# A change to a kernel

A Trainium2 kernel in raw Bass. Each change is traced through the code before it is run; then its result is given, and at the end why.

## The inputs

From the reference program:

~~~python
kernel_name = 'mk_gnn_preln_d1_gnn_r32_da4fb7'
~~~

The reference program's inputs, by name, type and shape:

~~~text
x: float32 [50000, 160]
src: int32 [50000]
dst: int32 [50000]
edge_attr_32: float32 [50000, 32]
node_vec1: float32 [50000, 1]
L0_gnn_W1: float32 [64, 8, 64]
L0_gnn_W2: float32 [32, 8, 64]
L0_gnn_W3: float32 [64, 8, 32]
L0_gnn_W4: float32 [32, 8, 32]
L0_gnn_Wm: float32 [160, 160]
L0_gnn_bm: float32 [160]
L0_gnn_Wu: float32 [320, 160]
L0_gnn_bu: float32 [160]
~~~

## The kernel

This version passes the check below. Parts that the changes do not touch are left out, as marked.

~~~python
import concourse.bass as bass
from concourse import mybir
from contextlib import ExitStack
F32 = mybir.dt.float32
BF16 = mybir.dt.bfloat16
I32 = mybir.dt.int32
ALU = mybir.AluOpType
ACT = mybir.ActivationFunctionType
N = 50000
S0, V0 = 64, 32
D = S0 + 3 * V0
EB = 8
DE = EB + 3 * EB
EPS = 1e-5
P = 128
G = 4
T = -(-N // (P * G)) * G
NB = T // G
NPAD = P * T
# ... lines 20 to 44 stand in the diff
        self.slot = u % RING
        self.par = u % 2
        self.turn = i * (UNROLL // RING) + u // RING
def after(k, n):
# ... lines 49 to 64 stand in the diff
        def sb(name, shape, dt):
            return ctx.enter_context(nc.sbuf_tensor(name, shape, dt))
        def sem(name):
            return ctx.enter_context(nc.semaphore(name))
        h_dram = nc.dram_tensor("h_dram", (NPAD, D), F32, kind="Internal").ap()
        et_dram = nc.dram_tensor("et_dram", (NB * 3 * DE, W), BF16, kind="Internal").ap()
        ident = sb("ident", [P, P], F32)
# ... lines 72 to 81 stand in the diff
        wma = sb("wma", [P, D], F32)
        wmb = sb("wmb", [P, D], F32)
        wmta = sb("wmta", [P, 2, P], F32)
        wmtb = sb("wmtb", [P, 2, P], F32)
        wub = sb("wub", [P, 2, D], F32)
        wfa = sb("wfa", [P, D], F32)
        wfb = sb("wfb", [P, D], F32)
        wta = sb("wta", [P, D], F32)
        wtb = sb("wtb", [P, D], F32)
        perm_a = sb("perm_a", [P, D], F32)
        perm_b = sb("perm_b", [V0, D], F32)
        src_i = sb("src_i", [P, NB, G], I32)
        dst_i = sb("dst_i", [P, NB, G], I32)
        part_i = sb("part_i", [P, 2, NB, G], I32)
        src_f = sb("src_f", [P, NB, 2, G], F32)
        src_b = sb("src_b", [P, NB, 2, G], BF16)
        prod = sb("prod", [P, 2, PRODUCTS, W], F32)
        prod_flat = prod[:, :, :, :].rearrange("p a b c -> p (a b c)")
# ... lines 100 to 106 stand in the diff
        er_s = sb("er_s", [P, 2, G, DE], F32)
        et_w = sb("et_w", [3 * DE, RING, W], BF16)
# ... lines 109 to 112 left out
        eps = sb("eps", [P, 1], F32)
        hta = sb("hta", [P, 2, W], F32)
        htb = sb("htb", [P, 2, W], F32)
# ... lines 116 to 121 stand in the diff
        count = sb("count", [P, G], F32)
        shift = sb("shift", [P, G], F32)
        row_f = sb("row_f", [P, 2, G], F32)
        m_s = sb("m_s", [P, G, D], F32)
        dd_s = sb("dd_s", [P, 2, G, D], F32)
        dst_slot = sb("dst_slot", [P, 2, G], I32)
        srcf_slot = sb("srcf_slot", [P, 2, 2, G], F32)
# ... lines 129 to 142 stand in the diff
        s_passed = sem("pool_waits_passed")
        s_passed_v = sem("vector_waits_passed")
# ... lines 145 to 151 left out
        s_h = sem("node_relu")
        s_ht_ps = sem("node_transposed")
        s_ht = sem("node_transposed_copied")
        s_base_ps = sem("node_product")
        s_base = sem("node_base")
        s_split = sem("edge_split_chain")
        s_ep = sem("edge_split")
        s_et_ps = sem("edge_transposed")
        s_et = sem("edge_transposed_copied")
# ... lines 161 to 165 left out
        s_mslot = sem("src_slots_ready")
        s_gath = [sem(f"h_gathered{q}") for q in range(2)]
# ... lines 168 to 173 stand in the diff
        s_md = sem("messages_in_psum")
# ... lines 175 to 179 left out
        def rows(ap, p0, p1, width, g):
            return ap.rearrange("(p t) c -> p (t c)", t=T)[p0:p1, bass.ds(g * (G * width), G * width)]
        x_head = x[0:(P - 1) * T, :]
        e_head = e[0:(P - 1) * T, :]
        def tail_rows(ap, width, g):
            return ap[(P - 1) * T:N, :].rearrange("(p t) c -> p (t c)", p=1)[:, bass.ds(g * (G * width), G * width)]
        N_WLOAD = [0]
# ... lines 187 to 200 stand in the diff
                    sp.dma_start(d[0:SPLIT, :], rows(head, 0, SPLIT, width, g)).then_inc(s[q], 16)
                    sp.dma_start(d[SPLIT:P - 1, :], rows(head, SPLIT, P - 1, width, g)).then_inc(s[q], 16)
                    if full:
                        sp.dma_start(d[P - 1:P, :], tail_rows(whole, width, g)).then_inc(s[q], 16)
                    else:
                        sp.sem_inc(s[q], 16)
            def store(g, q):
                sp.wait_ge(s_h, g + 1)
                sp.dma_start(rows(h_dram, 0, P, D, g), h_s[:, q].rearrange("p g c -> p (g c)")).then_inc(s_hst[q], 16)
                sp.wait_ge(s_et, g + 1)
                sp.dma_start(et_dram[bass.ds(g * (3 * DE), 3 * DE), :], et_w[:, q, :]).then_inc(s_est[q], 16)
                sp.wait_ge(s_base, g + 1)
                sp.dma_start(rows(out, 0, P, D, g), base_s[:, q].rearrange("p g c -> p (g c)")).then_inc(s_bst[q], 16)
            AHEAD = RING - 1
# ... lines 215 to 223 stand in the diff
                    node_block(i * RING + (q + 1), (q + 1) % RING, True)
            for g in range(43, 50):
                node_block(g, g % RING, g + AHEAD < B_FULL)
            with sp.Fori(7, 13) as i:
                for q in range(RING):
                    node_block(i * RING + (q + 1), (q + 1) % RING, False)
            for g in range(NB - AHEAD, NB):
                store(g, g % RING)
            for q in range(RING):
# ... lines 233 to 245 stand in the diff
            pool.memset(ident_b[:, :], 0.0).then_inc(s_const, 1)
            pool.memset(pick[:, :], 0.0).then_inc(s_const, 1)
            pool.memset(sum_b[:, :], 0.0).then_inc(s_const, 1)
            pool.memset(upto[:, :], 1.0).then_inc(s_const, 1)
            pool.iota(dump_row[:, :], [[0, 1]], base=DUMP, channel_multiplier=1,
                      allow_small_or_imprecise_dtypes=True).then_inc(s_const, 1)
            pool.wait_ge(s_const, 6)
            for m in (ident, ident_b):
                pool.affine_select(out=m[:, :], in_=m[:, :], compare_op=ALU.not_equal, fill=1.0, base=0,
                                   pattern=[[-1, P]], channel_multiplier=1).then_inc(s_const, 1)
            pool.affine_select(out=upto[:, :], in_=upto[:, :], compare_op=ALU.is_ge, fill=0.0, base=0,
                               pattern=[[-1, P]], channel_multiplier=1).then_inc(s_const, 1)
            for n in range(3):
                pool.affine_select(out=pick[:, :], in_=pick[:, :], compare_op=ALU.not_equal, fill=1.0, base=-DE * n,
                                   pattern=[[-1, DE]], channel_multiplier=1).then_inc(s_const, 1)
                pool.wait_ge(s_const, 10 + n)
            for n in range(4):
                pool.affine_select(out=sum_b[:, :], in_=sum_b[:, :], compare_op=ALU.not_equal, fill=1.0, base=-V0 * n,
                                   pattern=[[-1, V0]], channel_multiplier=1).then_inc(s_const, 1)
                pool.wait_ge(s_const, 13 + n)
            def wait(s, value):
                pool.wait_ge(s, value)
                pool.sem_inc(s_passed, 1)
            def split(b):
# ... lines 270 to 272 left out
                wait(s_e[b.slot], (b.turn + 1) * 48)
                if after(b.g, 2):
                    wait(s_et_ps, b.g - 1)
                part, rest, e_in = ep_s[:, b.par], er_s[:, b.par], e_s[:, b.slot]
                link(pool.tensor_copy(part[:, :, 0, :], e_in), 1)
                link(pool.tensor_tensor(rest, e_in, part[:, :, 0, :], ALU.subtract), 2)
# ... lines 279 to 285 stand in the diff
                    in_offset=bass.IndirectOffsetOnAxis(ap=dst_slot[:, q, t:t + 1], axis=0),
                ).then_inc(s_gath[q], 16)
            def scatter(k, q, t):
                if t in (0, 2):
                    wait(s_mdc, k * 4 + 3 + t // 2)
                if after(k, 1) or t > 0:
# ... lines 292 to 296 left out
            for q in range(RING):
                pool.wait_ge(s_hst[q], 16 * (NB // RING))
# ... lines 299 to 302 left out
            for q in range(RING):
                pool.wait_ge(s_bst[q], 16 * (NB // RING))
            def edge_block(k, q, with_gather=True):
                if with_gather:
                    wait(s_aux, k * AUX + 2)
                    wait(s_dslot, k + 3)
                if after(k, 2):
                    wait(s_rows, k - 1)
                for t in range(G):
                    if with_gather:
                        gather(k + 2, q, t)
                    if after(k, 2):
                        scatter(k - 2, q, t)
            for k in range(4):
                edge_block(k, k % 2)
            with pool.Fori(2, NB // 2 - 1) as i:
                for q in range(2):
                    edge_block(i * 2 + q, q)
            for k in range(NB - 2, NB + 2):
                edge_block(k, k % 2, with_gather=False)
# ... lines 323 to 357 stand in the diff
                    act.wait_ge(s_rstd, b.g - 1)
                nc.scalar.activation(std[:, b.par, :], mv[:, b.par, :, 1], ACT.Sqrt, bias=eps[:, 0:1],
                                     scale=1.0).then_inc(s_std, 1)
            def relu(b):
                act.wait_ge(s_z, b.g + 1)
                if after(b.g, RING):
                    act.wait_ge(s_hst[b.slot], b.turn * 16)
                nc.scalar.activation(h_s[:, b.slot, :, 0:S0], z_s[:, b.par, :, 0:S0], ACT.Relu)
                nc.scalar.activation(h_s[:, b.slot, :, S0:D].rearrange("p g (i c) -> p g i c", i=3),
                                     z_s[:, b.par, :, S0:D].rearrange("p g (c i) -> p g i c", i=3),
                                     ACT.Relu).then_inc(s_h, 1)
            def copy_transposed(b):
                act.wait_ge(s_ht_ps, b.g + 1)
                if after(b.g, 2):
                    act.wait_ge(s_base_ps, b.g - 1)
                nc.scalar.activation(hta[:, b.par, :], ps[:, b.par, :], ACT.Copy)
                nc.scalar.activation(htb[0:V0, b.par, :], ps[0:V0, 2, :], ACT.Copy).then_inc(s_ht, 1)
                act.wait_ge(s_et_ps, b.g + 1)
# ... lines 376 to 383 stand in the diff
            def slot_src(k, q):
                nc.scalar.activation(srcf_slot[:, q].rearrange("p a g -> p (a g)"),
# ... lines 386 to 406 stand in the diff
                    act.wait_ge(s_scat, (k - 1) * (G * 16))
                j = n % 2
                dest = m_s[:, 2 * j:2 * j + 2, :] if n < 2 else dd_s[:, q, 2 * j:2 * j + 2, :]
                nc.scalar.activation(dest, ps[:, 7, 0:2 * D].rearrange("p (a b) -> p a b", a=2), ACT.Copy).then_inc(s_mdc, 1)
            def copy_tp(k):
                act.wait_ge(s_contr, k + 1)
                if after(k, 1):
                    act.wait_ge(s_md, (k - 1) * 4 + 2)
# ... lines 415 to 421 stand in the diff
                    copy_tp(k - 1)
                if nxt:
                    if prev:
                        act.wait_ge(s_same, k)
                    slot_src(k + 1, o)
# ... lines 427 to 508 stand in the diff
                    last = v.bn_stats(out=stats[:, b.par, t, :], in_=x_s[:, b.slot, t, :])
# ... lines 510 to 512 left out
                for t in range(G):
                    last = v.bn_aggr(out=mv[:, b.par, t, :], in_=stats[:, b.par, t, :])
                last.then_inc(s_var, 1)
            def normalise(b):
                dve.wait_ge(s_std, b.g + 1)
                v.reciprocal(rstd[:, b.par, :], std[:, b.par, :]).then_inc(s_rstd, 1)
                dve.wait_ge(s_rstd, b.g + 1)
                if after(b.g, 2):
                    dve.wait_ge(s_h, b.g - 1)
# ... lines 522 to 525 left out
            def add_base(b):
                dve.wait_ge(s_base_ps, b.g + 1)
                if after(b.g, RING):
                    dve.wait_ge(s_bst[b.slot], b.turn * 16)
                for j in range(2):
                    last = v.tensor_tensor(base_s[:, b.slot, 2 * j:2 * j + 2, :],
# ... lines 532 to 553 stand in the diff
                                    pair, ALU.mult)
                    last = v.tensor_tensor(prod[:, q, f + 2:f + 4, :], op[:, Y3:Y3 + 2, :], pair, ALU.mult)
                last.then_inc(s_prod, 1)
            def owners(k, q):
                dve.wait_ge(s_rep, k * STEPS + OWNERS + 1)
                dve.wait_ge(s_mslot, k + 1)
# ... lines 560 to 566 stand in the diff
                dve.wait_ge(s_prod, k * STEPS + OWNERS + 1)
                v.scalar_tensor_tensor(out=shift[:, :], in0=count[:, :], scalar=1.5, in1=srcf_slot[:, q, 1, :],
                                       op0=ALU.is_gt, op1=ALU.mult).then_inc(s_shift, 1)
                dve.wait_ge(s_shift, k + 1)
                v.tensor_tensor(row_f[:, q, :], shift[:, :], srcf_slot[:, q, 0, :], ALU.add).then_inc(s_same, 1)
            def row_numbers(k, q):
                dve.wait_ge(s_same, k + 1)
# ... lines 574 to 598 stand in the diff
            last.then_inc(s_wt_ps, 1)
            pe.wait_ge(s_wt_sb, 1)
            for n in range(2):
                mm(ps[:, 2 + n, 0:D], wmta[:, n, :], wub[:, 0, :], start=True, stop=False)
# ... lines 603 to 637 stand in the diff
                if n == 0:
                    pe.wait_ge(s_gath[q], (c + 1) * (G * 16))
                    for t in range(G):
                        r = nc.tensor.transpose(ps[:, 6, P * t:P * (t + 1)], hg[:, q, t, 0:P], ident[:, :])
                elif n == 1:
# ... lines 643 to 649 stand in the diff
                    pe.wait_ge(s_etl[q], (c + 1) * 16)
                if u == OWNERS:
# ... lines 652 to 686 stand in the diff
                if u == EV2:
                    for j in range(2):
                        for i3 in range(3):
                            last = mm(tp_v[i3], sum_b[:, :], pr[:, FIRST[EV0 + i3] + 2 + j, :], start=False, stop=(j == 1))
                    last.then_inc(s_contr, 1)
            def messages(k, q, n):
                if n == 0:
                    pe.wait_ge(s_tp, k + 1)
                if n > 0 or after(k, 1):
                    pe.wait_ge(s_mdc, k * 4 + n)
                for t in (2 * (n % 2), 2 * (n % 2) + 1):
                    o = ps[:, 7, D * (t % 2):D * (t % 2 + 1)]
                    if n < 2:
                        mm(o, tpa[:, P * t:P * (t + 1)], wfa[:, :], start=True, stop=False)
                        last = mm(o, tpb[:, P * t:P * (t + 1)], wfb[:, :], start=False, stop=True)
# ... lines 702 to 721 stand in the diff
            edge_block(1, 1, 0)
            with pe.Fori(1, NB // 2 - 1) as i:
                for q in range(2):
                    edge_block(i * 2 + q, q, i)
# ... lines 726 to 731 stand in the diff
        "L0_gnn_bm", "L0_gnn_Wu", "L0_gnn_bu"]
# ... lines 733 to 746 left out
~~~

## The check

Each version is built for the chip and then run in the instruction-level simulator with its race detector on. The run must end, and the outputs must be finite and agree with the reference within bounds. A version can fail by a data race, a semaphore race, a deadlock, NaN or inf, wrong values, a read of memory that it has not written, or a refusal by the build. The simulator fills memory that was never written with NaN and refuses most reads of bytes that still belong to an earlier tile.

## Change 1, to the kernel above

~~~diff
--- before.py
+++ after.py
@@ -20,25 +20,24 @@
 TAIL = N - (P - 1) * T
 B_FULL = TAIL // G
 SPLIT = 112
-W = G * P
-DUMP = N
-assert TAIL % G == 0 and NPAD >= N + P
 RING = 7
 UNROLL = 2 * RING
 assert NB % UNROLL == 0
-STEPS = 7
-ES_A, ES_B, ES_C, OWNERS, EV0, EV1, EV2 = range(STEPS)
-REPS = {ES_A: (0, 1), ES_B: (2, 4), ES_C: (3, 5), EV0: (6, 7), EV1: (8, 9), EV2: (10, 11)}
-CHUNKS = {ES_A: 2, ES_B: 4, ES_C: 4, OWNERS: 0, EV0: 4, EV1: 4, EV2: 4}
+STEPS = 6
+ES0, ES1, OWNERS, EV0, EV1, EV2 = range(STEPS)
+REPS = {ES0: (0,), ES1: (1,), EV0: (2, 3), EV1: (4, 5), EV2: (6, 7)}
+CHUNKS = {ES0: 5, ES1: 5, OWNERS: 0, EV0: 4, EV1: 4, EV2: 4}
 FIRST = [sum(CHUNKS[v] for v in range(u)) for u in range(STEPS)]
 PRODUCTS = sum(CHUNKS.values())
-XS, XV, Y3 = 0, 1, 4
-OPERANDS = 6
-AUX_STEP = {0: 0, 4: 1, 5: 2, 6: 3}
-MD_STEP = {2: 0, 4: 1, 5: 2, 6: 3}
+XS, XV, Y3 = 0, 2, 5
+OPERANDS = 7
+BY_DMA = ((XS, 0), (XS + 1, V0), (XV, S0))
+AUX_STEP = {0: 0, 3: 1, 4: 2, 5: 3}
 AUX = 4
-def nothing(b):
-    pass
+MD_STEP = {1: (2, 3), 3: (1, 0), 4: (1, 1), 5: (1, 2)}
+W = G * P
+DUMP = N
+assert TAIL % G == 0 and NPAD >= N + P and S0 == 2 * V0 and P == 4 * V0
 class At:
     def __init__(self, i, u):
         self.g = i * UNROLL + u
@@ -49,16 +48,17 @@
     return not isinstance(k, int) or k >= n
 def pass_over_nodes(engine, *stages):
     for u in range(UNROLL):
-        for j, stage in enumerate(stages[:u + 1]):
-            stage(At(0, u - j))
+        for stage, lag in stages:
+            if u >= lag:
+                stage(At(0, u - lag))
     with engine.Fori(1, NB // UNROLL) as i:
         for u in range(UNROLL):
-            for j, stage in enumerate(stages):
-                stage(At(i, u - j))
-    for u in range(len(stages) - 1):
-        for j, stage in enumerate(stages):
-            if j > u:
-                stage(At(NB // UNROLL - 1, UNROLL + u - j))
+            for stage, lag in stages:
+                stage(At(i, u - lag))
+    for u in range(max(lag for _, lag in stages)):
+        for stage, lag in stages:
+            if u < lag:
+                stage(At(NB // UNROLL - 1, UNROLL + u - lag))
 def tp_message_passing(nc, x, src, dst, e, w1, w2, w3, w4, wm, bm, wu, bu, out):
     ctx = ExitStack()
     with ctx:
@@ -72,10 +72,10 @@
         ident_b = sb("ident_b", [P, P], BF16)
         upto = sb("upto", [P, P], F32)
         pick = sb("pick", [3 * DE, DE], BF16)
-        rep = sb("rep", [3 * DE, 12, P], BF16)
+        rep = sb("rep", [3 * DE, 8, P], BF16)
         sum_b = sb("sum_b", [P, V0], F32)
         dump_row = sb("dump_row", [P, 1], F32)
-        w1c = sb("w1c", [P, 4, S0], F32)
+        w1c = sb("w1c", [P, 2, 2, S0], F32)
         w2c = sb("w2c", [P, 2, S0], F32)
         w4c = sb("w4c", [P, 2, V0], F32)
         w3c = sb("w3c", [P, 2, P], F32)
@@ -100,7 +100,7 @@
         ring_cols = RING * G * D
         x_s, h_s = (prod_flat[:, n * ring_cols:(n + 1) * ring_cols].rearrange("p (r g d) -> p r g d", r=RING, g=G)
                     for n in range(2))
-        z_s = sb("z_s", [P, 2, G, D], F32)
+        z_s = prod_flat[:, 2 * ring_cols:2 * ring_cols + 2 * G * D].rearrange("p (q g d) -> p q g d", q=2, g=G)
         base_s = sb("base_s", [P, RING, G, D], F32)
         e_s = sb("e_s", [P, RING, G, DE], F32)
         ep_s = sb("ep_s", [P, 2, G, 3, DE], BF16)
@@ -116,6 +116,7 @@
         et = sb("et", [3 * DE, 2, W], BF16)
         hg = sb("hg", [P, 2, G, D], F32)
         operand = sb("operand", [P, 2, OPERANDS, W], F32)
+        ht_raw = sb("ht_raw", [P, W], F32)
         tpa = sb("tpa", [P, W], F32)
         tpb = sb("tpb", [P, W], F32)
         same = sb("same", [P, 2, G, P], F32)
@@ -129,14 +130,19 @@
         srcb_slot = sb("srcb_slot", [P, 2, 2, G], BF16)
         row_slot = sb("row_slot", [P, 2, G], I32)
         ps = ctx.enter_context(nc.psum_tensor("ps", [P, 8, W], F32))
-        def pair_of(q, u):
-            n = 2 * ((q * STEPS + u) % 2)
+        def pair_of(u):
+            n = 2 * (u % 2)
             return ps[:, n:n + 2, :]
         n_et = ps[0:3 * DE, 7, 0:W // 2].bitcast(BF16)
+        s_wuload = sem("node_weights_loaded")
         s_wload = sem("weights_loaded")
         s_iload = sem("indices_loaded")
         s_const = sem("pool_constants")
+        s_zero = sem("weights_zeroed")
+        s_pad = sem("indices_padded")
         s_prep = sem("vector_prep")
+        s_wt = sem("node_weights_ready")
+        s_scaled = sem("tensor_product_weights_ready")
         s_wt_ps = sem("weights_transposed")
         s_wt_sb = sem("weights_copied")
         s_tables = sem("tables_ready")
@@ -168,6 +174,7 @@
         s_rep = sem("edge_replicated")
         s_prod = sem("products_ready")
         s_contr = sem("products_contracted")
+        s_oper = [sem(f"operands_replicated{q}") for q in range(2)]
         s_aux = sem("aux_in_psum")
         s_auxc = sem("aux_copied")
         s_tp = sem("tensor_product_copied")
@@ -187,14 +194,6 @@
         block = ctx.enter_context(nc.Block())
         @block.sync
         def _(sp):
-            for table, flat in ((src_i, src), (dst_i, dst)):
-                if table is src_i:
-                    sp.wait_ge(s_prep, 2)
-                v = table[:, :, :].rearrange("p b g -> p (b g)")
-                head = flat[0:(P - 1) * T].rearrange("(p t) -> p t", t=T)
-                sp.dma_start(v[0:SPLIT, :], head[0:SPLIT, :]).then_inc(s_iload, 16)
-                sp.dma_start(v[SPLIT:P - 1, :], head[SPLIT:P - 1, :]).then_inc(s_iload, 16)
-                sp.dma_start(v[P - 1:P, 0:TAIL], flat[(P - 1) * T:N].rearrange("(p t) -> p t", p=1)).then_inc(s_iload, 16)
             def load(g, q, full):
                 for dst_t, head, whole, width, s in ((x_s, x_head, x, D, s_x), (e_s, e_head, e, DE, s_e)):
                     d = dst_t[:, q].rearrange("p g c -> p (g c)")
@@ -215,9 +214,16 @@
             def node_block(g, q, full):
                 load(g + AHEAD, (q + AHEAD) % RING, full)
                 store(g, q)
-            sp.wait_ge(s_prep, 4)
             for g in range(AHEAD):
                 load(g, g, True)
+            for table, flat in ((src_i, src), (dst_i, dst)):
+                if table is src_i:
+                    sp.wait_ge(s_pad, 1)
+                v = table[:, :, :].rearrange("p b g -> p (b g)")
+                head = flat[0:(P - 1) * T].rearrange("(p t) -> p t", t=T)
+                sp.dma_start(v[0:SPLIT, :], head[0:SPLIT, :]).then_inc(s_iload, 16)
+                sp.dma_start(v[SPLIT:P - 1, :], head[SPLIT:P - 1, :]).then_inc(s_iload, 16)
+                sp.dma_start(v[P - 1:P, 0:TAIL], flat[(P - 1) * T:N].rearrange("(p t) -> p t", p=1)).then_inc(s_iload, 16)
             node_block(0, 0, True)
             with sp.Fori(0, 6) as i:
                 for q in range(RING):
@@ -233,13 +239,24 @@
                 sp.wait_ge(s_est[q], 16 * (NB // RING))
             def load_et(k, q):
                 sp.dma_start(et[:, q, :], et_dram[bass.ds(k * (3 * DE), 3 * DE), :]).then_inc(s_etl[q], 16)
+            def replicate_operands(k, q):
+                sp.wait_ge(s_auxc, k * AUX + 1)
+                if after(k, 2):
+                    sp.wait_ge(s_prod, (k - 1) * STEPS)
+                for slot, row in BY_DMA:
+                    for r in range(4):
+                        sp.dma_start(operand[V0 * r:V0 * (r + 1), q, slot, :],
+                                     ht_raw[row:row + V0, :]).then_inc(s_oper[q], 16)
             load_et(0, 0)
             load_et(1, 1)
+            replicate_operands(0, 0)
+            replicate_operands(1, 1)
             with sp.Fori(1, NB // 2) as i:
                 for q in range(2):
                     k = i * 2 + q
                     sp.wait_ge(s_rep, (k - 2) * STEPS + STEPS)
                     load_et(k, q)
+                    replicate_operands(k, q)
         @block.gpsimd
         def _(pool):
             pool.memset(ident[:, :], 0.0).then_inc(s_const, 1)
@@ -279,7 +296,7 @@
                 link(pool.tensor_copy(part[:, :, 1, :], rest), 3)
                 link(pool.tensor_tensor(rest, rest, part[:, :, 1, :], ALU.subtract), 4)
                 pool.tensor_copy(part[:, :, 2, :], rest).then_inc(s_ep, 1)
-            pass_over_nodes(pool, split)
+            pass_over_nodes(pool, (split, 0))
             def gather(k, q, t):
                 pool.indirect_dma_start(
                     out=hg[:, q, t, :], out_offset=None, in_=h_dram,
@@ -323,35 +340,32 @@
             pool.wait_ge(s_scat, NB * G * 16)
         @block.scalar
         def _(act):
-            def ld(dst_ap, src_ap):
-                act.dma_start(dst_ap, src_ap).then_inc(s_wload, 16)
-                N_WLOAD[0] += 16
-            act.wait_ge(s_prep, 1)
-            for b in range(EB):
-                ld(w1c[S0 * (b % 2):S0 * (b % 2 + 1), b // 2, :], w1[:, b, :])
-                ld(w2c[V0 * (b % 4):V0 * (b % 4 + 1), b // 4, :], w2[:, b, :])
-                ld(w4c[V0 * (b % 4):V0 * (b % 4 + 1), b // 4, :], w4[:, b, :])
+            def ld(dst_ap, src_ap, s=s_wload):
+                act.dma_start(dst_ap, src_ap).then_inc(s, 16)
+                if s is s_wload:
+                    N_WLOAD[0] += 16
+            def in_order(dst_a, dst_b, mat, s=s_wload):
+                vec = mat[S0:D, :].rearrange("(c i) n -> c i n", i=3)
+                ld(dst_a[0:S0, :], mat[0:S0, :], s)
+                ld(dst_a[S0:S0 + V0, :], vec[:, 0, :], s)
+                ld(dst_a[S0 + V0:P, :], vec[:, 1, :], s)
+                ld(dst_b[0:V0, :], vec[:, 2, :], s)
+            act.wait_ge(s_zero, 1)
+            in_order(wta, wtb, wu[0:D, :], s_wuload)
+            ld(wtb[V0:V0 + 1, :], bu.rearrange("(o n) -> o n", o=1), s_wuload)
+            act.wait_ge(s_zero, 2)
+            for r in range(4):
+                rows_r = slice(V0 * r, V0 * (r + 1))
+                for j in range(2):
+                    ld(w1c[rows_r, j, :, :], w1[:, 4 * j + r, :].rearrange("(h a) c -> a h c", h=2))
+                ld(w2c[rows_r, :, :], w2.rearrange("a (j r) c -> r a j c", r=4)[r])
+                ld(w4c[rows_r, :, :], w4.rearrange("a (j r) c -> r a j c", r=4)[r])
             ld(w3c[0:S0, :, :], w3.rearrange("a (j b) c -> a j (b c)", j=2))
-            def in_order(dst_a, dst_b, mat):
-                vec = mat[S0:D, :].rearrange("(c i) n -> c i n", i=3)
-                ld(dst_a[0:S0, :], mat[0:S0, :])
-                ld(dst_a[S0:S0 + V0, :], vec[:, 0, :])
-                ld(dst_a[S0 + V0:P, :], vec[:, 1, :])
-                ld(dst_b[0:V0, :], vec[:, 2, :])
             in_order(wma, wmb, wm)
             ld(wmb[V0:V0 + 1, :], bm.rearrange("(o n) -> o n", o=1))
             ld(wmb[S0:P, :], wm[0:S0, :])
-            in_order(wta, wtb, wu[0:D, :])
-            ld(wtb[V0:V0 + 1, :], bu.rearrange("(o n) -> o n", o=1))
             ld(wub[:, 0, :], wu[D:D + P, :])
             ld(wub[0:D - P, 1, :], wu[D + P:2 * D, :])
-            act.wait_ge(s_wt_ps, 1)
-            nc.scalar.activation(wmta[:, :, :], ps[:, 0, 0:2 * P].rearrange("p (a b) -> p a b", a=2), ACT.Copy)
-            nc.scalar.activation(wmtb[0:V0, :, :], ps[0:V0, 1, 0:2 * P].rearrange("p (a b) -> p a b", a=2),
-                                 ACT.Copy).then_inc(s_wt_sb, 1)
-            act.wait_ge(s_wt_ps, 2)
-            nc.scalar.activation(wfa[:, :], ps[:, 2, 0:D], ACT.Copy)
-            nc.scalar.activation(wfb[:, :], ps[:, 3, 0:D], ACT.Copy).then_inc(s_wt_sb, 1)
             def deviation(b):
                 act.wait_ge(s_var, b.g + 1)
                 if after(b.g, 2):
@@ -376,8 +390,14 @@
                 if after(b.g, RING):
                     act.wait_ge(s_est[b.slot], b.turn * 16)
                 nc.scalar.activation(et_w[:, b.slot, :], n_et, ACT.Copy).then_inc(s_et, 1)
-            pass_over_nodes(act, deviation, relu, copy_transposed)
-            act.wait_ge(s_tables, 1)
+            pass_over_nodes(act, (copy_transposed, 2), (deviation, 0), (relu, 1))
+            act.wait_ge(s_wt_ps, 1)
+            nc.scalar.activation(wmta[:, :, :], ps[:, 0, 0:2 * P].rearrange("p (a b) -> p a b", a=2), ACT.Copy)
+            nc.scalar.activation(wmtb[0:V0, :, :], ps[0:V0, 1, 0:2 * P].rearrange("p (a b) -> p a b", a=2),
+                                 ACT.Copy).then_inc(s_wt_sb, 1)
+            act.wait_ge(s_wt_ps, 2)
+            nc.scalar.activation(wfa[:, :], ps[:, 2, 0:D], ACT.Copy)
+            nc.scalar.activation(wfb[:, :], ps[:, 3, 0:D], ACT.Copy).then_inc(s_wt_sb, 1)
             def slot_dst(k, q):
                 nc.scalar.activation(dst_slot[:, q, :], dst_i[:, bass.ds(k, 1), :].rearrange("p b g -> p (b g)"),
                                      ACT.Copy).then_inc(s_dslot, 1)
@@ -386,21 +406,23 @@
                                      src_f[:, bass.ds(k, 1)].rearrange("p b a g -> p (b a g)"), ACT.Copy)
                 nc.scalar.activation(srcb_slot[:, q].rearrange("p a g -> p (a g)"),
                                      src_b[:, bass.ds(k, 1)].rearrange("p b a g -> p (b a g)"), ACT.Copy).then_inc(s_mslot, 1)
-            def copy_aux(k, q, n):
+            def copy_aux(k, q, n, turn):
                 act.wait_ge(s_aux, k * AUX + n + 1)
                 if n == 0:
-                    for r in range(2):
-                        last = nc.scalar.activation(operand[S0 * r:S0 * (r + 1), q, XS, :], ps[0:S0, 6, :], ACT.Copy)
-                    for i3 in range(2):
-                        for r in range(4):
-                            last = nc.scalar.activation(operand[V0 * r:V0 * (r + 1), q, XV + i3, :],
-                                                        ps[S0 + V0 * i3:S0 + V0 * (i3 + 1), 6, :], ACT.Copy)
+                    if after(k, 1):
+                        act.wait_ge(s_oper[1 - q], (turn + 1) * (4 * len(BY_DMA) * 16))
+                    if after(k, 2):
+                        act.wait_ge(s_prod, (k - 1) * STEPS)
+                    nc.scalar.activation(ht_raw[:, :], ps[:, 6, :], ACT.Copy).then_inc(s_auxc, 1)
+                    act.wait_ge(s_auxc, k * AUX + 1)
+                    for r in range(4):
+                        nc.scalar.activation(operand[V0 * r:V0 * (r + 1), q, XV + 1, :], ht_raw[S0 + V0:P, :], ACT.Copy)
                 elif n == 1:
                     for r in range(4):
                         last = nc.scalar.activation(operand[V0 * r:V0 * (r + 1), q, XV + 2, :], ps[0:V0, 6, :], ACT.Copy)
+                    last.then_inc(s_auxc, 1)
                 else:
-                    last = nc.scalar.activation(operand[:, q, Y3 + n - 2, :], ps[:, 6, :], ACT.Copy)
-                last.then_inc(s_auxc, 1)
+                    nc.scalar.activation(operand[:, q, Y3 + n - 2, :], ps[:, 6, :], ACT.Copy).then_inc(s_auxc, 1)
             def copy_md(k, q, n):
                 act.wait_ge(s_md, k * 4 + n + 1)
                 if n == 2 and after(k, 2):
@@ -415,7 +437,7 @@
                 nc.scalar.activation(tpa[:, :], ps[:, 4, :], ACT.Copy)
                 nc.scalar.activation(tpb[0:V0, :], ps[0:V0, 5, :], ACT.Copy)
                 nc.scalar.activation(tpb[S0:P, :], ps[S0:P, 5, :], ACT.Copy).then_inc(s_tp, 1)
-            def edge_block(k, q, nxt=True, nxt2=True):
+            def edge_block(k, q, c, nxt=True, nxt2=True):
                 o = 1 - q
                 prev = after(k, 1)
                 if prev:
@@ -427,82 +449,67 @@
                 if nxt2:
                     act.wait_ge(s_aux, k * AUX + 2)
                     slot_dst(k + 2, q)
-                if nxt and prev:
-                    act.wait_ge(s_prod, k * STEPS)
-                for n in range(4):
-                    if nxt:
-                        copy_aux(k + 1, o, n)
+                if nxt:
+                    copy_aux(k + 1, o, 0, c)
+                if after(k, 2):
+                    copy_md(k - 2, q, 3)
+                for n in range(3):
                     if prev:
                         copy_md(k - 1, o, n)
+                    if nxt:
+                        copy_aux(k + 1, o, n + 1, c)
             slot_dst(0, 0)
             slot_dst(1, 1)
             slot_src(0, 0)
             for n in range(AUX):
-                copy_aux(0, 0, n)
-            for k in range(4):
-                edge_block(k, k % 2)
-            with act.Fori(2, NB // 2 - 1) as i:
+                copy_aux(0, 0, n, None)
+            edge_block(0, 0, 0)
+            edge_block(1, 1, 0)
+            with act.Fori(1, NB // 2 - 1) as i:
                 for q in range(2):
-                    edge_block(i * 2 + q, q)
-            edge_block(NB - 2, 0, nxt2=False)
-            edge_block(NB - 1, 1, nxt=False, nxt2=False)
+                    edge_block(i * 2 + q, q, i)
+            edge_block(NB - 2, 0, NB // 2 - 1, nxt2=False)
+            edge_block(NB - 1, 1, NB // 2 - 1, nxt=False, nxt2=False)
             copy_tp(NB - 1)
+            copy_md(NB - 2, 0, 3)
             for n in range(4):
                 copy_md(NB - 1, 1, n)
         @block.vector
         def _(dve):
             v = nc.vector
-            for m in (w3c[:, :, :], wmb[:, :], wub[:, :, :], wtb[:, :], wmtb[:, :, :]):
+            v.memset(wtb[:, :], 0.0).then_inc(s_zero, 1)
+            for m in (w3c[:, :, :], wmb[:, :], wub[:, :, :], wmtb[:, :, :]):
                 last = v.memset(m, 0.0)
+            last.then_inc(s_zero, 1)
+            for m, value in ((htb[:, :, :], 0.0), (tpb[:, :], 0.0), (perm_a[:, :], 0.0), (perm_b[:, :], 0.0),
+                             (eps[:, :], EPS), (dst_i[:, :, :], 0)):
+                last = v.memset(m, value)
             last.then_inc(s_prep, 1)
-            v.memset(dst_i[:, :, :], 0)
-            v.memset(eps[:, :], EPS)
-            v.memset(tpb[:, :], 0.0)
             dve.wait_ge(s_const, 6)
             v.tensor_scalar(src_i[:, :, :].rearrange("p b g -> p (b g)"),
-                            dump_row[:, 0:1].to_broadcast([P, T]), 0.0, None, ALU.add).then_inc(s_prep, 1)
-            v.memset(htb[:, :, :], 0.0).then_inc(s_prep, 1)
-            v.memset(x_s[:, :, :, :], 0.0)
-            v.memset(e_s[:, :, :, :], 0.0).then_inc(s_prep, 1)
-            dve.wait_ge(s_prep, 4)
+                            dump_row[:, 0:1].to_broadcast([P, T]), 0.0, None, ALU.add).then_inc(s_pad, 1)
+            dve.wait_ge(s_prep, 1)
             v.memset(tpb[V0:V0 + 1, :], 1.0)
-            v.memset(htb[V0:V0 + 1, :, :], 1.0).then_inc(s_prep, 1)
-            dve.wait_ge(s_const, 12)
-            for r in range(12):
-                if r < 4:
-                    cols, n = pick[:, 2 * r:2 * r + 2], S0
-                elif r < 6:
-                    cols, n = pick[:, 4 * (r - 4):4 * (r - 4) + 4], V0
-                else:
-                    i3, j = (r - 6) // 2, (r - 6) % 2
-                    cols, n = pick[:, EB:DE].rearrange("k (b i) -> k i b", i=3)[:, i3, 4 * j:4 * j + 4], V0
-                v.tensor_copy(rep[:, r, :].rearrange("k (b a) -> k b a", a=n),
-                              cols[:, :, None].to_broadcast([3 * DE, P // n, n]))
-            dve.wait_ge(s_wload, N_WLOAD[0])
-            half = 0.5 ** 0.5
-            for m, scale in ((w1c, (S0 * EB) ** -0.5 * half), (w2c, (3.0 * V0 * EB) ** -0.5 * half),
-                             (w4c, (V0 * EB) ** -0.5 * half), (w3c, (S0 * EB) ** -0.5 * half)):
-                v.tensor_scalar(m[:, :, :], m[:, :, :], scale, None, ALU.mult)
-            v.memset(perm_a[:, :], 0.0)
-            v.memset(perm_b[:, :], 0.0).then_inc(s_prep, 1)
-            dve.wait_ge(s_prep, 6)
+            v.memset(htb[V0:V0 + 1, :, :], 1.0)
             dve.wait_ge(s_const, 9)
             v.tensor_copy(perm_a[0:S0, 0:S0], ident[0:S0, 0:S0])
-            for i3, (m, r0) in enumerate(((perm_a, S0), (perm_a, S0 + V0), (perm_b, 0))):
+            for m, r0, i3 in ((perm_a, S0, 0), (perm_a, S0 + V0, 1), (perm_b, 0, 2)):
                 last = v.tensor_copy(m[r0:r0 + V0, S0:D].rearrange("r (c i) -> r i c", i=3)[:, i3, :],
                                      ident[r0:r0 + V0, r0:r0 + V0])
             last.then_inc(s_prep, 1)
-            dve.wait_ge(s_prep, 7)
+            dve.wait_ge(s_prep, 2)
+            dve.wait_ge(s_wuload, 80)
             v.tensor_tensor(wta[:, :], wta[:, :], perm_a[:, :], ALU.add)
-            v.tensor_tensor(wtb[0:V0, :], wtb[0:V0, :], perm_b[:, :], ALU.add).then_inc(s_prep, 1)
-            dve.wait_ge(s_iload, 96)
-            v.tensor_copy(src_f[:, :, 0, :], src_i[:, :, :])
-            v.tensor_scalar(part_i[:, 0], src_i[:, :, :], 8, 8, ALU.logical_shift_right, ALU.logical_shift_left)
-            v.tensor_scalar(part_i[:, 1], src_i[:, :, :], 255, None, ALU.bitwise_and).then_inc(s_prep, 1)
-            dve.wait_ge(s_prep, 9)
-            v.tensor_scalar(src_f[:, :, 1, :], src_f[:, :, 0, :], -1.0, dump_row[:, 0:1], ALU.mult, ALU.add)
-            v.tensor_copy(src_b[:, :, 0, :], part_i[:, 0])
-            v.tensor_copy(src_b[:, :, 1, :], part_i[:, 1]).then_inc(s_tables, 1)
+            v.tensor_tensor(wtb[0:V0, :], wtb[0:V0, :], perm_b[:, :], ALU.add).then_inc(s_wt, 1)
+            dve.wait_ge(s_const, 12)
+            for r in range(8):
+                if r < 2:
+                    cols = pick[:, 4 * r:4 * r + 4]
+                else:
+                    i3, j = (r - 2) // 2, (r - 2) % 2
+                    cols = pick[:, EB:DE].rearrange("k (b i) -> k i b", i=3)[:, i3, 4 * j:4 * j + 4]
+                v.tensor_copy(rep[:, r, :].rearrange("k (b a) -> k b a", a=V0),
+                              cols[:, :, None].to_broadcast([3 * DE, 4, V0]))
             def statistics(b):
                 dve.wait_ge(s_x[b.slot], (b.turn + 1) * 48)
                 for t in range(G):
@@ -532,22 +539,34 @@
                                            ps[:, 3 + 2 * b.par + j, 0:2 * D].rearrange("p (a b) -> p a b", a=2),
                                            x_s[:, b.slot, 2 * j:2 * j + 2, :], ALU.add)
                 last.then_inc(s_base, 1)
-            pass_over_nodes(dve, statistics, normalise, nothing, add_base)
-            def products(k, q, u):
+            pass_over_nodes(dve, (statistics, 0), (normalise, 1), (add_base, 3))
+            dve.wait_ge(s_iload, 96)
+            v.tensor_copy(src_f[:, :, 0, :], src_i[:, :, :])
+            v.tensor_scalar(part_i[:, 0], src_i[:, :, :], 8, 8, ALU.logical_shift_right, ALU.logical_shift_left)
+            v.tensor_scalar(part_i[:, 1], src_i[:, :, :], 255, None, ALU.bitwise_and).then_inc(s_prep, 1)
+            dve.wait_ge(s_prep, 3)
+            v.tensor_scalar(src_f[:, :, 1, :], src_f[:, :, 0, :], -1.0, dump_row[:, 0:1], ALU.mult, ALU.add)
+            v.tensor_copy(src_b[:, :, 0, :], part_i[:, 0])
+            v.tensor_copy(src_b[:, :, 1, :], part_i[:, 1]).then_inc(s_tables, 1)
+            dve.wait_ge(s_wload, N_WLOAD[0])
+            half = 0.5 ** 0.5
+            for m, scale in ((w1c[:, :, :, :], (S0 * EB) ** -0.5 * half), (w2c[:, :, :], (3.0 * V0 * EB) ** -0.5 * half),
+                             (w4c[:, :, :], (V0 * EB) ** -0.5 * half), (w3c[:, :, :], (S0 * EB) ** -0.5 * half)):
+                last = v.tensor_scalar(m, m, scale, None, ALU.mult)
+            last.then_inc(s_scaled, 1)
+            def products(k, q, c, u):
                 dve.wait_ge(s_rep, k * STEPS + u + 1)
                 if u == 0:
                     dve.wait_ge(s_auxc, (k + 1) * AUX)
+                    dve.wait_ge(s_oper[q], (c + 1) * (4 * len(BY_DMA) * 16))
                     if after(k, 2):
                         dve.wait_ge(s_contr, k - 1)
-                pair = pair_of(q, u)
+                pair = pair_of(u)
                 op = operand[:, q]
                 f = FIRST[u]
-                if u == ES_A:
-                    last = v.tensor_tensor(prod[:, q, f:f + 2, :], op[:, XS:XS + 1, :].to_broadcast([P, 2, W]), pair, ALU.mult)
-                elif u in (ES_B, ES_C):
-                    v.tensor_tensor(prod[:, q, f, :], op[:, XS, :], pair[:, 0, :], ALU.mult)
-                    last = v.tensor_tensor(prod[:, q, f + 1:f + 4, :], op[:, XV:XV + 3, :],
-                                           pair[:, 1:2, :].to_broadcast([P, 3, W]), ALU.mult)
+                if u in (ES0, ES1):
+                    last = v.tensor_tensor(prod[:, q, f:f + 5, :], op[:, XS:XS + 5, :],
+                                           pair[:, 0:1, :].to_broadcast([P, 5, W]), ALU.mult)
                 else:
                     i3 = u - EV0
                     v.tensor_tensor(prod[:, q, f:f + 2, :], op[:, XV + i3:XV + i3 + 1, :].to_broadcast([P, 2, W]),
@@ -560,7 +579,7 @@
                 if after(k, 2):
                     dve.wait_ge(s_md, (k - 2) * 4 + 4)
                 for t in range(G):
-                    last = v.scalar_tensor_tensor(out=same[:, q, t, :], in0=pair_of(q, OWNERS)[:, 0, P * t:P * (t + 1)],
+                    last = v.scalar_tensor_tensor(out=same[:, q, t, :], in0=pair_of(OWNERS)[:, 0, P * t:P * (t + 1)],
                                                   scalar=srcf_slot[:, q, 0, t:t + 1], in1=upto[:, :],
                                                   op0=ALU.is_equal, op1=ALU.mult, accum_out=count[:, t:t + 1])
                 last.then_inc(s_prod, 1)
@@ -574,25 +593,54 @@
                 if after(k, 2):
                     dve.wait_ge(s_scat, (k - 1) * (G * 16))
                 v.tensor_copy(row_slot[:, q, :], row_f[:, q, :]).then_inc(s_rows, 1)
-            def edge_block(k, q):
+            def edge_block(k, q, c):
                 for u in range(STEPS):
                     if u == OWNERS:
                         owners(k, q)
                     else:
-                        products(k, q, u)
+                        products(k, q, c, u)
                     if u == EV0 and after(k, 1):
                         row_numbers(k - 1, 1 - q)
             for k in range(2):
-                edge_block(k, k)
+                edge_block(k, k, 0)
             with dve.Fori(1, NB // 2) as i:
                 for q in range(2):
-                    edge_block(i * 2 + q, q)
+                    edge_block(i * 2 + q, q, i)
             row_numbers(NB - 1, 1)
         @block.tensor
         def _(pe):
             mm = nc.tensor.matmul
+            pe.wait_ge(s_const, 16)
+            pe.wait_ge(s_wt, 1)
+            def transposes(b):
+                pe.wait_ge(s_h, b.g + 1)
+                if after(b.g, 1):
+                    pe.wait_ge(s_ht, b.g)
+                for t in range(G):
+                    nc.tensor.transpose(ps[:, b.par, P * t:P * (t + 1)], h_s[:, b.slot, t, 0:P], ident[:, :])
+                for t in range(G):
+                    last = nc.tensor.transpose(ps[0:V0, 2, P * t:P * (t + 1)], h_s[:, b.slot, t, P:D], ident[:, :])
+                last.then_inc(s_ht_ps, 1)
+                pe.wait_ge(s_ep, b.g + 1)
+                if after(b.g, 1):
+                    pe.wait_ge(s_et, b.g)
+                for t in range(G):
+                    last = nc.tensor.transpose(n_et[:, P * t:P * (t + 1)],
+                                               ep_s[:, b.par, t].rearrange("p a b -> p (a b)"), ident_b[:, :])
+                last.then_inc(s_et_ps, 1)
+            def product(b):
+                pe.wait_ge(s_ht, b.g + 1)
+                if after(b.g, 2):
+                    pe.wait_ge(s_base, b.g - 1)
+                for t in range(G):
+                    o = ps[:, 3 + 2 * b.par + t // 2, D * (t % 2):D * (t % 2 + 1)]
+                    mm(o, hta[:, b.par, P * t:P * (t + 1)], wta[:, :], start=True, stop=False)
+                    last = mm(o, htb[:, b.par, P * t:P * (t + 1)], wtb[:, :], start=False, stop=True)
+                last.then_inc(s_base_ps, 1)
+            pass_over_nodes(pe, (product, 1), (transposes, 0))
+            pe.wait_ge(s_base, NB)
+            pe.wait_ge(s_et, NB)
             pe.wait_ge(s_wload, N_WLOAD[0])
-            pe.wait_ge(s_const, 16)
             for n, m in enumerate((wma, wmb)):
                 nc.tensor.transpose(ps[:, 0, P * n:P * (n + 1)], m[:, 0:P], ident[:, :])
                 last = nc.tensor.transpose(ps[0:D - P, 1, P * n:P * (n + 1)], m[:, P:D], ident[:, :])
@@ -603,35 +651,7 @@
                 last = mm(ps[:, 2 + n, 0:D], wmtb[:, n, :], wub[:, 1, :], start=False, stop=True)
             last.then_inc(s_wt_ps, 1)
             pe.wait_ge(s_wt_sb, 2)
-            pe.wait_ge(s_prep, 8)
-            def transposes(b):
-                pe.wait_ge(s_h, b.g + 1)
-                if after(b.g, 1):
-                    pe.wait_ge(s_ht, b.g)
-                for t in range(G):
-                    nc.tensor.transpose(ps[:, b.par, P * t:P * (t + 1)], h_s[:, b.slot, t, 0:P], ident[:, :])
-                for t in range(G):
-                    last = nc.tensor.transpose(ps[0:V0, 2, P * t:P * (t + 1)], h_s[:, b.slot, t, P:D], ident[:, :])
-                last.then_inc(s_ht_ps, 1)
-                pe.wait_ge(s_ep, b.g + 1)
-                if after(b.g, 1):
-                    pe.wait_ge(s_et, b.g)
-                for t in range(G):
-                    last = nc.tensor.transpose(n_et[:, P * t:P * (t + 1)],
-                                               ep_s[:, b.par, t].rearrange("p a b -> p (a b)"), ident_b[:, :])
-                last.then_inc(s_et_ps, 1)
-            def product(b):
-                pe.wait_ge(s_ht, b.g + 1)
-                if after(b.g, 2):
-                    pe.wait_ge(s_base, b.g - 1)
-                for t in range(G):
-                    o = ps[:, 3 + 2 * b.par + t // 2, D * (t % 2):D * (t % 2 + 1)]
-                    mm(o, hta[:, b.par, P * t:P * (t + 1)], wta[:, :], start=True, stop=False)
-                    last = mm(o, htb[:, b.par, P * t:P * (t + 1)], wtb[:, :], start=False, stop=True)
-                last.then_inc(s_base_ps, 1)
-            pass_over_nodes(pe, transposes, product)
-            pe.wait_ge(s_base, NB)
-            pe.wait_ge(s_et, NB)
+            pe.wait_ge(s_scaled, 1)
             def aux(k, q, c, n):
                 if after(k, 1) or n > 0:
                     pe.wait_ge(s_auxc, k * AUX + n)
@@ -643,7 +663,7 @@
                     for t in range(G):
                         r = nc.tensor.transpose(ps[0:V0, 6, P * t:P * (t + 1)], hg[:, q, t, P:D], ident[:, :])
                 else:
-                    r = mm(ps[:, 6, :], w3c[:, n - 2, :], operand[:, q, XS, :], start=True, stop=True)
+                    r = mm(ps[:, 6, :], w3c[:, n - 2, :], ht_raw[:, :], start=True, stop=True)
                 r.then_inc(s_aux, 1)
             def replicate(k, q, c, u):
                 if u == 0:
@@ -652,35 +672,29 @@
                     pe.wait_ge(s_mslot, k + 1)
                 if after(k, 1) or u >= 2:
                     pe.wait_ge(s_prod, k * STEPS + u - 1)
-                pair = pair_of(q, u)
+                pair = pair_of(u)
                 if u == OWNERS:
                     for t in range(G):
                         for n in range(2):
                             last = mm(pair[:, 0, P * t:P * (t + 1)], srcb_slot[:, q, n, t:t + 1].to_broadcast([P, P]),
                                       ident_b[:, :], start=(n == 0), stop=(n == 1))
                 else:
-                    for j in range(2):
-                        last = mm(pair[:, j, :], rep[:, REPS[u][j], :], et[:, q, :], start=True, stop=True)
+                    for j, r in enumerate(REPS[u]):
+                        last = mm(pair[:, j, :], rep[:, r, :], et[:, q, :], start=True, stop=True)
                 last.then_inc(s_rep, 1)
             tp_s = [ps[0:S0, 4, :], ps[S0:P, 5, :]]
             tp_v = [ps[S0:S0 + V0, 4, :], ps[S0 + V0:P, 4, :], ps[0:V0, 5, :]]
             def contract(k, q, u):
                 pe.wait_ge(s_prod, k * STEPS + u + 1)
-                if u == ES_A and after(k, 1):
+                if u == ES0 and after(k, 1):
                     pe.wait_ge(s_tp, k)
                 pr = prod[:, q]
                 f = FIRST[u]
-                if u == ES_A:
+                if u in (ES0, ES1):
                     for h in range(2):
-                        mm(tp_s[h], w1c[:, h, :], pr[:, f + h, :], start=True, stop=False)
-                elif u == ES_B:
-                    mm(tp_s[0], w1c[:, 2, :], pr[:, f, :], start=False, stop=False)
+                        mm(tp_s[h], w1c[:, u, h, :], pr[:, f + h, :], start=(u == ES0), stop=False)
                     for i3 in range(3):
-                        mm(tp_v[i3], w4c[:, 0, :], pr[:, f + 1 + i3, :], start=True, stop=False)
-                elif u == ES_C:
-                    mm(tp_s[1], w1c[:, 3, :], pr[:, f, :], start=False, stop=False)
-                    for i3 in range(3):
-                        mm(tp_v[i3], w4c[:, 1, :], pr[:, f + 1 + i3, :], start=False, stop=False)
+                        mm(tp_v[i3], w4c[:, u, :], pr[:, f + 2 + i3, :], start=(u == ES0), stop=False)
                 else:
                     for j in range(2):
                         mm(tp_s[j], w2c[:, j, :], pr[:, f + j, :], start=False, stop=(u == EV2))
@@ -702,20 +716,21 @@
                     else:
                         last = mm(o, same[:, q, t, :], m_s[:, t, :], start=True, stop=True)
                 last.then_inc(s_md, 1)
-            CONTRACT = {ES_A: [], ES_B: [], ES_C: [ES_A], OWNERS: [ES_B], EV0: [ES_C], EV1: [EV0], EV2: [EV1]}
+            CONTRACT = {OWNERS: ES0, EV0: ES1, EV1: EV0, EV2: EV1}
             def edge_block(k, q, c, nxt=True):
                 o = 1 - q
-                prev = after(k, 1)
                 for u in range(STEPS):
                     replicate(k, q, c, u)
-                    if u == 0 and prev:
+                    if u == 0 and after(k, 1):
                         contract(k - 1, o, EV2)
-                    for w in CONTRACT[u]:
-                        contract(k, q, w)
+                    if u in CONTRACT:
+                        contract(k, q, CONTRACT[u])
+                    if u in MD_STEP:
+                        ago, n = MD_STEP[u]
+                        if after(k, ago):
+                            messages(k - ago, o if ago == 1 else q, n)
                     if nxt and u in AUX_STEP:
                         aux(k + 1, o, c + q, AUX_STEP[u])
-                    if prev and u in MD_STEP:
-                        messages(k - 1, o, MD_STEP[u])
             for n in range(AUX):
                 aux(0, 0, 0, n)
             edge_block(0, 0, 0)
@@ -726,6 +741,7 @@
             edge_block(NB - 2, 0, NB // 2 - 1)
             edge_block(NB - 1, 1, NB // 2 - 1, nxt=False)
             contract(NB - 1, 1, EV2)
+            messages(NB - 2, 0, 3)
             for n in range(4):
                 messages(NB - 1, 1, n)
 _INS = ["x", "src", "dst", "edge_attr_32", "L0_gnn_W1", "L0_gnn_W2", "L0_gnn_W3", "L0_gnn_W4", "L0_gnn_Wm",
~~~

### Trace

1. Hunks in diff order.
- Constants: STEPS 7→6; `ES0, ES1` replace three scalar steps; OPERANDS 7; BY_DMA; MD_STEP carries a block distance.
- `pass_over_nodes`: stages carry lags.
- Buffers: rep 12→8, w1c reshaped, `z_s` becomes a view of prod, `ht_raw` is new.
- `pair_of(u)`; new semaphores s_wuload, s_zero, s_pad, s_wt, s_scaled, s_oper.
- SP: x/e loads before index loads; `replicate_operands` sends 12 DMAs per block.
- Pool: signature only.
- ACT: weight loads re-ordered; weight copies moved after the node pass; `act.wait_ge(s_tables, 1)` removed; copy_aux and edge_block reordered.
- DVE: preparation re-ordered, with index tables and weight scaling after the node pass.
- PE: node pass before the weight products; aux reads ht_raw; messages 3 runs one block later.

2. Space. PRODUCTS = 5+5+0+12 = 22, as before (2+4+4+0+12). operand adds 2·512·4 = 4096 B, ht_raw 2048 B; z_s gives back 2·4·160·4 = 5120 B, rep 4·128·2 = 1024 B. Net growth is 0. The prod view ends at 2·4480+1280 = 10240 of 22528 columns, in bounds.

3. Removed memsets of x_s and e_s. T = 392, TAIL = 216, B_FULL = 54. Does the short partition 127 read unwritten bytes? Loads 0 to 5 are `load(g, g, True)`, and `node_block(0, 0, True)` fills slot 6 in full. Later short loads leave stale finite rows. Closed.

4. z_s inside prod. The first write of prod is products(0), after `dve.wait_ge(s_auxc, (k + 1) * AUX)`, which ACT signals after its last relu. The h_s region is covered through s_hst, which Pool waits on before the gathers. Closed.

5. Node pass. At step u, ACT runs copy_transposed(u-2), deviation(u), relu(u-1); DVE runs statistics(u), normalise(u-1), add_base(u-3); PE runs product(u-1), transposes(u). Is there a cycle? copy_transposed(u-2) needs transposes(u-2), which needs relu(u-2) from ACT step u-1. normalise(u-1) needs deviation(u-1), also earlier. add_base(u-3) needs product(u-3), which needs copy_transposed(u-3) from ACT step u-1. No cycle.

6. Early weights. in_order gives 4 DMAs plus the bias, 5·16 = 80, matching `dve.wait_ge(s_wuload, 80)`. The wtb memset precedes the first s_zero; the other zeroed weights precede the second. PE waits s_wt before product. Indices load after s_pad, which follows the dst_i memset and the src_i fill. Closed.

7. Layout. rep row r<2 selects scalar columns 4r..4r+3, each spread over 32 rows. w1c[V0·r.., j, h] holds w1[32h+a, 4j+r], and prod row f+h carries channels 32h+a. w4c and w2c keep the b%4, b//4 arrangement. The contraction sums match. Each `start=(u == ES0)` covers its own quadrants: bank 4 has 0-1, 2, 3, and bank 5 has 2-3, 0. The Trainium skill's PSUM page makes `has_written` clear per bank and quadrant, so none clears another's bits.

8. ht_raw, one buffer. For block 1, copy_aux(1,1,0,0) waits s_oper[0] ≥ 192 = 12·16, all DMAs of block 0. For k+1 the wait is (c+1)·192 on block k's semaphore. PE's two aux matmuls of block k are finished because ACT waited s_aux for n = 3. ACT's own read follows `act.wait_ge(s_auxc, k * AUX + 1)`. w3c rows 64..127 are zero, so full-height ht_raw is harmless. Closed.

9. operand[q]. Both writers wait s_prod ≥ (k-1)·6, meaning products(k-2) are complete. DVE then waits s_auxc = 4(k+1) and s_oper[q] = (c+1)·192. For k = 2, c = 1: 12 and 384. SP blocks in replicate(2) on s_auxc ≥ 9, which ACT block 1 provides from PE block 1. No cycle.

10. PSUM pairs. Step u writes at most banks 2(u%2) and the next one after s_prod ≥ 6k+u-1, so product u-2 is done; STEPS is even, so parity carries over blocks. Closed.

11. Delayed messages. messages(k-2,3) at PE step 1 needs s_mdc ≥ 4(k-2)+3, from ACT block k-1. owners(k) waits s_md ≥ 4(k-2)+4 before rewriting same[q]. Pool's scatter t=2 needs copy_md(k-2,3), which ACT block k issues after copy_aux(k+1,0); that needs nothing of Pool later than the gathers of Pool block k-1. The tail adds messages(NB-2,3) and copy_md(NB-2,0,3). No cycle.

12. Removed `act.wait_ge(s_tables, 1)`. They read dst_i, src_f and src_b. The writers are the index DMAs (s_iload) and DVE, which ends with `v.tensor_copy(src_b[:, :, 1, :], part_i[:, 1]).then_inc(s_tables, 1)`. What now orders ACT after them?
Between its node pass and slot_dst, ACT waits only s_wt_ps 1 and 2. PE raises those after `pe.wait_ge(s_base, NB)`, `pe.wait_ge(s_et, NB)` and `pe.wait_ge(s_wload, N_WLOAD[0])`.
s_base = 98 is raised by add_base(97). In DVE's order, `dve.wait_ge(s_iload, 96)` and all table writes come after it. s_wload counts only ACT's weight DMAs. So s_wt_ps 2 implies nothing about s_tables.

13. Could a later wait cover it? PE's `pe.wait_ge(s_scaled, 1)` follows the tables in DVE order, but it comes after both s_wt_ps increments, and ACT meets its effect only at copy_aux(0,...), after the three slot copies. Neither slot function holds a wait. A Pool wait in left-out lines could not help, since no Pool signal reaches ACT in between. The overview page of the Trainium skill says engines run in parallel and synchronise only through semaphores.

14. Timing. After s_base 98, DVE runs six table operations over 392 or more elements per partition, while PE and ACT do a handful of small transposes, matmuls and copies. The two are of comparable length, so real overlap is likely for src_b and src_f. For dst_i the DMA has probably landed long before.

15. Weighing. Layout, counts, buffers and wait cycles close. The missing edge in step 12 is present on every schedule: the read of dst_i against its DMA and the reads of src_f and src_b against DVE writes are unordered. It is met at the first slot copies, before any edge output. A read of unwritten tables would be a consequence of the same fault. The forecast is a data race.

Verdict before the run: it fails with a data race (chance of passing: 5 in 100).

### Result

The version failed with a data race.

~~~text
RaceCondition: Single-core race (core 0)
READ(src_f) without proper synchronization with prior op WRITE(src_f) which is DVE instruction #1499, but this READ is only synchronized with DVE instructions through #1498.
Prior Instruction I-3610 : DVE TensorCopy wait:S[indices_loaded]>=96 out=[dt.float32@src_f_set:[[784, 128], [8, 98], [1, 4]]] in=[dt.int32@src_i_set:[[392, 128], [1, 392]]] 
Current Instruction I-2563 : ACT Activation out=[dt.float32@srcf_slot_set:[[16, 128], [1, 8]]] in=[dt.float32@src_f_set:[[784, 128], [1, 8]], 0, 1, 0] func=ActivationFunctionType.Copy 
~~~

## Trying a fix

Step 12 found it: ACT I-2563, `slot_src(0, 0)`, reads src_f unordered against DVE #1499 (I-3610). Removing `act.wait_ge(s_tables, 1)` set it off. One wait before the first slot copy must order src_f, src_b and dst_i; placed there, it leaves the moved weight copies free.

~~~diff
--- before.py
+++ after.py
@@ -399,4 +399,5 @@
             nc.scalar.activation(wfa[:, :], ps[:, 2, 0:D], ACT.Copy)
             nc.scalar.activation(wfb[:, :], ps[:, 3, 0:D], ACT.Copy).then_inc(s_wt_sb, 1)
+            act.wait_ge(s_tables, 1)
             def slot_dst(k, q):
                 nc.scalar.activation(dst_slot[:, q, :], dst_i[:, bass.ds(k, 1), :].rearrange("p b g -> p (b g)"),
~~~

The increment of s_tables sits on DVE's last table write, which follows its wait for all 96 counts of s_iload, so one wait covers all three tables. DVE reaches it needing only add_base and the index loads, neither of which needs ACT after its node pass, so no cycle arises. No buffer or count changes. The remaining risk is a fault in the reordered edge pass that the first message hid; its counts close on paper. Chance of passing: 88 in 100.

The patched version passed the check.

The run confirms that the version with the one wait restored passes; it does not test other places for the wait, and the patched version was not run on a chip. The patch cures the fault. It gives up an early start of `slot_dst(0, 0)` and `slot_dst(1, 1)`: they read only dst_i, for which `act.wait_ge(s_iload, 96)` would do, with the `s_tables` wait moved down to just before the call `slot_src(0, 0)`.

## Why change 1 failed

The deciding rule, from the overview page of the Trainium skill, is that engines run in parallel and synchronise only through semaphores. Before the change `act.wait_ge(s_tables, 1)` stood between ACT's node pass and its slot copies, and DVE built the tables before its own node pass. A chip could read unfinished tables too (not run).

The trace in hindsight. Steps 12 and 13 decided it: `s_wt_ps` says nothing about the tables, and `s_scaled` reaches ACT only at the first copy_aux. Recounted: growth 4096 + 2048 - 5120 - 1024 = 0; 12 DMAs give 192 per block; six table operations on DVE.

The failing run settles the src_f pair. Its message names neither src_b nor dst_i. Step 15 lists dst_i against its DMA, which is read earlier by `slot_dst(0, 0)`; no wait on `s_iload` reaches ACT in the printed code. Step 15's claim that this pair is unordered on every schedule is not shown, though. A DMA's semaphore write lands only after the earlier writes of the same DMA engine, and SP now issues the later node loads, which DVE waits for, behind the index loads. Those waits may therefore order dst_i by way of `s_base` and `s_wt_ps`. The report does not decide this, and why it names src_f first stays open. The patched version orders all three, dst_i by way of DVE's own wait on `s_iload`. The closed suspicions of steps 2 to 11 are consistent with its pass.

Step 14's durations, and its "probably landed long before", were guesses. Step 13's remark on Pool holds from printed lines: between the node pass and the slot copies ACT waits only for `s_wt_ps`, and PE's waits between its own node pass and those increments are on `s_base`, `s_et`, `s_wload` and `s_wt_sb`, none of which Pool raises in the printed lines.

To carry over. When a one-time table build moves behind another stage and a consumer's wait is deleted, list every semaphore that consumer still waits on before its first read of the tables and check that one of them is raised, directly or through a chain of waits on other engines, after the last table write that the consumer reads has completed, in the producer's new order.
